# A change to a kernel

A Trainium2 kernel in raw Bass. Each change is traced through the code before it is run; then its result is given, and at the end why.

## The kernel

This version passes the check below. Parts that the changes do not touch are left out, as marked.

~~~python
from contextlib import ExitStack
import concourse.bass as bass
from concourse import mybir
ALU = mybir.AluOpType
ACT = mybir.ActivationFunctionType
AXX = mybir.AxisListType.X
F32 = mybir.dt.float32
F32R = mybir.dt.float32r
BF16 = mybir.dt.bfloat16
I32 = mybir.dt.int32
U32 = mybir.dt.uint32
ds = bass.ds
P = 128
LN_EPS = 1e-5
CAPACITY_FACTOR = 1.25
TOP_K = 2
GN = 8
GROUPS = P // GN
CPG = 3
WINDOWS = ((0, 6), (2, 8), (5, 8))
ROWS = GROUPS * CPG
STEPS = 4
SG = GROUPS // STEPS
SC = SG * CPG
SEGS = 2
ROUNDS = 4
RUNS = 8 * ROUNDS
U = 9
PARTS = ((0, 3), (3, 6), (6, 9))
RANGE = 48
def edge_columns(E):
    assert RANGE % (2 * SC) == 0
    return -(-(-(-E // P)) // RANGE) * RANGE
def padded_edges(E):
    return P * edge_columns(E) + max(P * U, edge_columns(E))
def gnn_ffn_kernel(nc, a, out, E):
    x, src, dst, pairs = a["x"], a["src"], a["dst"], a["pairs"]
    N, D = out.shape
    NX, _, F = a["W1"].shape
    T = -(-N // P)
    REST = N - (T - 1) * P
    KD, KF = D // P, F // P
    COLS = edge_columns(E)
    EDGES = P * COLS
    KEYS = GN * T
    SHIFT = 9
    THIRD = (1 << SHIFT) // CPG + 1
    assert all(r // CPG == r * THIRD >> SHIFT for r in range(ROWS))
    MID = KEYS // 2
    WIN = [(lo * T, hi * T) for lo, hi in WINDOWS]
    WIN_AT = [sum(hi - lo for lo, hi in WIN[:j]) * SG for j in range(CPG + 1)]
    HSTEPS = COLS // SC
    SEG = COLS // SEGS
    POS_BITS = SEG.bit_length()
    LOW_BITS = 6
    RSTEPS = -(-SEGS * RUNS // (2 * SC)) * 2
    NRANGE = COLS // RANGE
    BATCH = P * U
    MAXB = -(-EDGES // BATCH) + 1
    BIG = float(EDGES)
    CAP = float(-(-N * CAPACITY_FACTOR // NX))
    GT = 3
    NG = (T - 1) // GT
    CF = TOP_K * KF
    assert T % 2 == 1 and T == NG * GT + 1 and NG % 2 == 0
    assert T * P << POS_BITS < 1 << 24 and COLS % SEGS == 0 and SEG < 1 << (LOW_BITS + 8)
    assert HSTEPS % 2 == 0 and STEPS % 2 == 0 and KEYS <= 512 and MID <= 256
    assert WIN[0][0] == 0 and WIN[1][1] == WIN[2][1] == KEYS and WIN[1][0] <= WIN[0][1]
    x1_dram = nc.dram_tensor("x1_dram", (T * P, D), F32, kind="Internal").ap()
    starts_dram = nc.dram_tensor("starts_dram", (T, GROUPS), I32, kind="Internal").ap()
    h_table = nc.dram_tensor("h_table", (T * P, 2 * D), F32, kind="Internal").ap()
    with ExitStack() as ctx:
        def sb(name, shape, dt=F32):
            return ctx.enter_context(nc.sbuf_tensor(name, shape, dt))
        def sem(name):
            return ctx.enter_context(nc.semaphore(name))
        ident = sb("ident", [P, P])
        ident_r = sb("ident_r", [P, P], F32R)
        iota = sb("iota", [P, P])
        iota_src = sb("iota_src", [P, P, SC], BF16)
        iota_key = sb("iota_key", [P, KEYS, SG], BF16)
        order = sb("order", [ROWS, ROWS], BF16)
        ones = sb("ones", [P, P])
        zero = sb("zero", [P, P])
        dinv = sb("dinv", [P, T])
        eps = sb("eps", [P, 1])
# ... lines 87 to 91 left out
        W = sb("W", [P, KD, D])
# ... lines 93 to 95 left out
        before = sb("before", [T, T])
# ... lines 97 to 123 left out
        neg_mean = sb("neg_mean", [P, T])
        xsq = sb("xsq", [P, T])
# ... lines 126 to 129 left out
        rstd = sb("rstd", [P, T])
        shift = sb("shift", [P, T])
        stats = sb("stats", [P, 6])
        xin = sb("xin", [P, 2, D])
        x1 = sb("x1", [P, 2, D])
        zst = sb("zst", [P, 2, D])
# ... lines 136 to 145 left out
        WORD = 4
        TAB_AT = nc.sbuf_usable_end - (T * 2 * D + 2 * P * T) * WORD
        TAB_AT -= TAB_AT % 64
        ADJ_AT = TAB_AT + T * 2 * D * WORD
        REGION_END = ADJ_AT + 2 * P * T * WORD
        assert nc.sbuf_base <= TAB_AT, (nc.sbuf_base, TAB_AT)
        def tenants(at, end=REGION_END):
            place_at = [at]
            def take(name, shape, dt=F32):
                size = 2 if dt == BF16 else WORD
                for n in shape[1:]:
                    size *= n
                t = nc.alloc_sbuf_tensor_at(name, shape, dt, offset=place_at[0])
                place_at[0] += -(-size // 64) * 64
                assert place_at[0] <= end
                return t
            return take
        tab = tenants(TAB_AT)("tab", [P, T, 2 * D], F32R)
        room = tenants(ADJ_AT)
        adj = [room(f"adj{k}", [P, P * T], F32R) for k in range(2)]
        xs = tenants(ADJ_AT)("xs", [P, T, D])
        room = tenants(TAB_AT, ADJ_AT)
# ... lines 168 to 173 left out
        runs_i = room("runs_i", [P, SEGS, RUNS + 1], I32)
        run_pos = room("run_pos", [P, SEGS, RUNS + 1], I32)
        run_int = [room(f"run_int{i}", [P, SEGS, RUNS], I32) for i in range(6)]
        run_val = room("run_val", [P, 4, RSTEPS * SC], BF16)
        low_i = room("low_i", [P, COLS], I32)
        high_i = room("high_i", [P, COLS], I32)
        low7 = room("low7", [P, COLS], BF16)
        high = room("high", [P, COLS], BF16)
        unused = room("unused", [P, T, D], BF16)
        xn, xnT = x1, zst
        room = tenants(ADJ_AT)
        rows = room("rows", [P, U, 2 * D])
        onehot = room("onehot", [P, U, P])
        dst_gen = room("dst_gen", [P, COLS], I32)
        hit = room("hit", [P, T, NRANGE])
        cand = room("cand", [P, T, NRANGE])
        gmin, gmax, gpos = (room(n, [P, NRANGE]) for n in ("gmin", "gmax", "gpos"))
        lim = room("lim", [P, 2, T])
        span = room("span", [T, 4])
# ... lines 193 to 199 left out
        room = tenants(TAB_AT)
# ... lines 201 to 216 left out
        banks = [ctx.enter_context(nc.psum_tensor(f"bank{i}", [P, 512], F32)) for i in range(8)]
        h_ps, turn_ps, deg = banks[0:2], banks[2:4], banks[4]
        cum_ps, off_ps, flag_ps = banks[5], banks[6], banks[7]
        adj_ps, acc, zsum, rt_ps = banks[0:SG], banks[4:6], banks[6], banks[7]
        edge_ps = banks[7][:, 0:2 * ROWS]
        lim_ps = banks[0:2]
        table_ps = [banks[2][0:1, 128 * k:128 * k + T] for k in range(3)]
        zt_ps, h1_ps, y_ps = banks[0:2], banks[2:6], banks[6:8]
        held = sem("held")
        consts = sem("consts")
        x_parts = [(0, 12), (12, 24), (24, 36), (36, T)]
        x_in = [sem(f"x_in{i}") for i in range(len(x_parts))]
        edges_in = sem("edges_in")
        weights_in = sem("weights_in")
        dve_pro = sem("dve_pro")
        xstat = sem("xstat")
        sd_made = sem("sd_made")
        xn_ready = sem("xn_ready")
        xn_turned = sem("xn_turned")
        xnT_ready = sem("xnT_ready")
# ... lines 237 to 250 left out
        lo_made = sem("lo_made")
# ... lines 252 to 305 left out
        res_free = sem("res_free")
        N_CONSTS = 20 + CPG
        N_WEIGHTS = 16 * 7
        EPI = 8
        NORM = 4
        PREP = 2
        ROUTE_IX, ROUTE_W, ROUTE_WTS, ROUTE_W1, ROUTE_END = 18, 23, 24, 26, 29
        MARKS = 9
        FOUND = MARKS + SEGS * (2 * ROUNDS - 1) + 2
        DEG = FOUND + 12 + 2
        DINV = DEG + 1
        CUM = DINV + 11
        RSTD = CUM + 2
        STARTS = CUM + 1
        G_LIM, G_SPAN = 9, 15
        block = ctx.enter_context(nc.Block())
        def hold(eng, semaphore, value):
            eng.wait_ge(semaphore, value)
            eng.sem_inc(held, 1)
        def tile(buf, t):
            return buf[:, ds(t, 1), :].rearrange("p o d -> p (o d)")
        def is_dense(eng):
            eng.wait_ge(flag_ready, 1)
            return eng.value_load(flag[0:1, 0:1], min_val=0, max_val=EDGES + 4 * T * GROUPS) == 0
        def by_runs(eng):
            eng.wait_ge(runs_flag_ready, 1)
            return eng.value_load(runs_flag[0:1, 0:1], min_val=0, max_val=EDGES + P * SEGS) == 0
        def block_edges(eng, d):
            return (eng.value_load(table[0:1, 0, ds(d, 1)], min_val=0, max_val=EDGES),
                    eng.value_load(table[0:1, 1, ds(d, 1)], min_val=1, max_val=MAXB),
                    eng.value_load(table[0:1, 2, ds(d, 1)], min_val=0, max_val=MAXB * T))
        def x1_group(g, n):
            return x1_dram[ds(g * (GT * P), n * P), :].rearrange("(t p) d -> p t d", p=P)
        @block.sync
        def _(sp):
# ... lines 341 to 344 left out
            for i, (lo, hi) in enumerate(x_parts):
                sp.dma_start(xs[:, lo:hi, :], x[lo * P:hi * P, :].rearrange("(t p) d -> p t d", p=P)).then_inc(x_in[i], 16)
            sp.dma_start(W[:, :, :], a["W"].rearrange("(k p) n -> p k n", p=P)).then_inc(weights_in, 16)
            sp.dma_start(Wr[:, :, :], a["Wr"].rearrange("(k p) n -> p k n", p=P)).then_inc(weights_in, 16)
            sp.dma_start(br[:, :], a["br"].rearrange("(o n) -> o n", o=1)).then_inc(weights_in, 16)
            for buf, name in ((bias_bc, "b"), (slope_bc, "prelu_a"), (gamma_bc, "gamma"), (beta_bc, "beta")):
                sp.dma_start(buf[:, :], a[name].rearrange("(o n) -> o n", o=1).to_broadcast([P, D])).then_inc(weights_in, 16)
            sp.wait_ge(dve_pro, STARTS)
            sp.dma_start(starts_dram[:, :], starts[:, :]).then_inc(starts_out, 16)
            sp.wait_ge(starts_out, 16)
# ... lines 355 to 357 left out
                def load_edges(d, k):
                    hold(sp, raw_free, d + 1)
                    for g in range(GROUPS):
                        e = nc.s_assert_within(sp.value_load(starts_row[0:1, ds(d * GROUPS + g, 1)]), 0, EDGES,
                                               skip_runtime_bounds_check_because="counts of edges sum to at most all of them")
                        sp.dma_start(raw[g * CPG:(g + 1) * CPG, k, :, :].rearrange("j p s -> j (p s)"),
                                     pairs[ds(e, P * CPG), :].rearrange("(j p) s -> j (p s)", j=CPG)).then_inc(raw_in[k], 16)
# ... lines 365 to 368 left out
            with sp.Else():
                sp.wait_ge(lo_made, T + 2)
                sp.dma_start(dst_gen[:, :], dst[0:EDGES].rearrange("(p c) -> p c", p=P)).then_inc(g_dst_in, 16)
                sp.dma_start(h_table.rearrange("(t p) d -> p t d", p=P), tab[:, :, :].bitcast(F32)).then_inc(h_stored, 16)
                sp.wait_ge(table_ready, 1)
                with sp.Fori(0, T) as d:
                    start, n, first = block_edges(sp, d)
                    with sp.Fori(0, n) as j:
                        b = first + j
                        at = nc.s_assert_within(start + j * BATCH, 0, EDGES, skip_runtime_bounds_check_because="a block's last batch starts before its last edge")
                        def edges(t, lo, hi):
                            return t[ds(at, BATCH)].rearrange("(p u) -> p u", u=U)[:, lo:hi]
                        for h, (lo, hi) in enumerate(PARTS):
                            sp.wait_ge(slot_free, b * U + hi)
                            sp.dma_start(src_ix[h][:, :], edges(src, lo, hi)).then_inc(src_in[h], 16)
                            if h == 0:
                                sp.wait_ge(dst_free, b + 1)
# ... lines 386 to 396 left out
            def store(t, kk, n):
                sp.wait_ge(done, t * 2 + (2 * GT * 2 + 2))
                sp.dma_start(out[ds(t * P, n), :], res[0:n, kk, :]).then_inc(res_stored, 16)
                sp.wait_ge(res_stored, t * 16 + 16)
                sp.sem_inc(res_free, 1)
# ... lines 402 to 406 left out
        def _(pool):
# ... lines 408 to 431 left out
            def load_tile(d, k):
                g.dma_start(xin[:, k, :], x[ds(d * P, P), :]).then_inc(tile_in[k], 16)
            pool.sem_inc(low_biased, 1)
            pool.sem_inc(zsum_done, 2)
            g.memset(zacc[:, :], 0.0).then_inc(zacc_clear, 1)
            pool.wait_ge(zacc_clear, 1)
            def add_bias(d):
                hold(pool, low_kept, d + 3)
                pool.wait_ge(epi, d * EPI + (EPI + 1))
                g.tensor_tensor(low_b[:, :], low[:, :], bias_bc[:, :], ALU.add).then_inc(low_biased, 1)
            def store_x1(d, k):
                hold(pool, epi, d * EPI + (2 * EPI + 4))
                g.dma_start(x1_dram[ds(d * P, P), :], x1[:, k, :]).then_inc(x1_stored[k], 16)
            def finish_x1(k, stored):
                hold(pool, x1_stored[k], stored)
                pool.sem_inc(x1_out, 1)
            def add_z(d, k, n):
                hold(pool, zsum_done, d + 2)
                pool.wait_ge(epi, d * EPI + 3 * EPI)
                g.tensor_tensor(zacc[0:n, :], zacc[0:n, :], zst[0:n, k, :], ALU.add).then_inc(zsum_done, 1)
            with pool.If(is_dense(pool)):
                def ends(d, k, turn, ahead=True):
                    add_bias(d)
                    add_z(d - 1, 1 - k, P)
                    store_x1(d, k)
                    if ahead:
                        load_tile(d + 2, k)
                    finish_x1(k, turn * 16 + 16)
                load_tile(0, 0)
                load_tile(1, 1)
                add_bias(0)
                store_x1(0, 0)
                load_tile(2, 0)
                finish_x1(0, 16)
                with pool.Fori(0, T // 2 - 1) as i:
                    ends(i * 2 + 1, 1, i)
                    ends(i * 2 + 2, 0, i + 1)
                ends(T - 2, 1, T // 2 - 1, False)
                ends(T - 1, 0, T // 2, False)
                add_z(T - 1, 0, REST)
            with pool.Else():
                pool.wait_ge(lo_made, T + 2)
                for buf, pattern, m in ((gpos, [[RANGE, NRANGE]], COLS), (block_node, [[P, T]], 0), (batch_starts, [[BATCH, MAXB]], 0)):
                    g.iota(buf[:, :], pattern, base=0, channel_multiplier=m, allow_small_or_imprecise_dtypes=True).then_inc(g_consts, 1)
# ... lines 476 to 498 left out
            def bc(row, n):
                return row[:, :].rearrange("p (o d) -> p o d", o=1).to_broadcast([P, n, D])
            def prepare(gr, k, n, ahead):
                hold(pool, done, gr * (2 * GT) + 2 * GT)
                hold(pool, z_made, gr * GT + n)
                g.tensor_tensor(zb[:, k, 0:n, :], zf[:, k, 0:n, :], bc(b2w, n), ALU.add).then_inc(prep, 1)
                g.tensor_tensor(x1b[:, k, 0:n, :], x1f[:, k, 0:n, :], bc(beta_bc, n), ALU.add).then_inc(prep, 1)
                if ahead:
                    hold(pool, prep, gr * PREP + 3 * PREP)
                    g.dma_start(x1f[:, k, 0:ahead, :], x1_group(gr + 2, ahead)).then_inc(x1_in[k], 16)
            def power(t):
                hold(pool, norm, t * NORM + 3 * NORM)
                g.tensor_tensor(rstdf[:, ds(t, 1)], vare[:, ds(t, 1)], neg_half[:, :], ALU.pow).then_inc(pow_ready, 1)
# ... lines 512 to 517 left out
            def powers_and_next(gr, k, n, ahead):
                for m in range(GT):
                    power(gr * GT + m)
                prepare(gr + 2, k, n, ahead)
# ... lines 522 to 530 left out
        def _(dve):
            v = nc.vector
            pro = [0]
            def step(ins):
                pro[0] += 1
                ins.then_inc(dve_pro, 1)
            def settled():
                dve.wait_ge(dve_pro, pro[0])
            dve.sem_inc(raw_free, 2)
            dve.sem_inc(epi, 2 * EPI)
# ... lines 541 to 591 left out
            settled()
            v.tensor_copy(ident_r[:, :], ident[:, :]).then_inc(consts, 1)
            v.tensor_scalar(first_key[:, :], block_key[:, :], row_key[:, :], None, ALU.add).then_inc(decoded, 1)
            dve.wait_ge(runs_checked, 1)
            v.tensor_copy(runs_flag[:, :], flag_ps[0:1, 8:9]).then_inc(runs_flag_ready, 1)
            def one_hot(hot, numbers, values):
                n, c = hot.shape[1], hot.shape[2]
                return v.tensor_tensor(hot, numbers, values.rearrange("p (o c) -> p o c", o=1).to_broadcast([P, n, c]), ALU.is_equal)
            with dve.If(by_runs(dve)):
                def run_step(c, k):
                    cols = ds(c * SC, SC)
                    dve.wait_ge(counted, c + 1)
                    one_hot(hot_run[k][:, 2], iota_src[:, 0:T, :], run_val[:, 1, cols]).then_inc(run_hit, 1)
                    one_hot(hot_src[:, k, :, :], iota_src[:, :, :], run_val[:, 0, cols]).then_inc(ones_ready, 1)
                    dve.wait_ge(run_hit, c + 1)
                    for i in range(2):
                        v.tensor_tensor(hot_run[k][:, i], hot_run[k][:, 2],
                                        run_val[:, 2 + i, cols].rearrange("p (o c) -> p o c", o=1).to_broadcast([P, T, SC]), ALU.mult).then_inc(ones_ready, 1)
                with dve.Fori(0, RSTEPS // 2) as i:
                    run_step(i * 2, 0)
                    run_step(i * 2 + 1, 1)
            with dve.Else():
                def degree_step(c, k):
                    dve.wait_ge(counted, c + 1)
                    one_hot(hot_src[:, k, :, :], iota_src[:, :, :], low7[:, ds(c * SC, SC)]).then_inc(ones_ready, 1)
                    one_hot(hot_blk[k], iota_src[:, 0:T, :], high[:, ds(c * SC, SC)]).then_inc(ones_ready, 1)
                v.tensor_scalar(low_i[:, :], dst_all[:, 0:COLS], P - 1, None, ALU.bitwise_and).then_inc(gen_hist, 1)
                v.tensor_scalar(high_i[:, :], dst_all[:, 0:COLS], P.bit_length() - 1, None, ALU.logical_shift_right).then_inc(gen_hist, 1)
                dve.wait_ge(gen_hist, 2)
                v.tensor_copy(low7[:, :], low_i[:, :]).then_inc(gen_hist, 1)
                v.tensor_copy(high[:, :], high_i[:, :]).then_inc(gen_hist, 1)
                dve.wait_ge(gen_hist, 4)
                with dve.Fori(0, HSTEPS // 2) as i:
                    degree_step(i * 2, 0)
                    degree_step(i * 2 + 1, 1)
            dve.wait_ge(deg_ready, 1)
            step(v.tensor_copy(deg_sb[:, :], deg[:, 0:T]))
            settled()
            step(v.tensor_tensor(deg_sb[:, :], deg_sb[:, :], deg[:, T:2 * T], ALU.add))
            assert pro[0] == DEG
            dve.wait_ge(sd_made, 1)
            step(v.reciprocal(dinv[:, :], sd[:, :]))
            assert pro[0] == DINV
            dve.wait_ge(cum_made, 1)
            step(v.tensor_copy(cum[:, :], cum_ps[0:T, 0:4 * GROUPS + 1]))
# ... lines 637 to 648 left out
            assert pro[0] == STARTS
            v.tensor_copy(flag[:, :], flag_ps[0:1, 0:1]).then_inc(flag_ready, 1)
            dve.sem_inc(lo_made, 2)
            dve.wait_ge(sd_made, 2)
            step(v.reciprocal(rstd[:, :], sd1[:, :]))
            assert pro[0] == RSTD
            settled()
            def normalise(t, k):
                dve.wait_ge(xn_turned, t + 1)
                v.tensor_scalar(xn[:, k, :], tile(xs, t), neg_mean[:, ds(t, 1)], rstd[:, ds(t, 1)], ALU.add, ALU.mult).then_inc(xn_ready, 1)
            def low_part(t, k):
                dve.wait_ge(hi_made, t + 1)
                v.scalar_tensor_tensor(out=tile(tab, t)[:, D:2 * D], in0=h_ps[k][:, 0:D], scalar=dinv[:, ds(t, 1)],
                                       in1=tile(tab, t)[:, 0:D].bitcast(F32), op0=ALU.mult, op1=ALU.subtract).then_inc(lo_made, 1)
            normalise(0, 0)
            normalise(1, 1)
            with dve.Fori(0, T // 2 - 1) as i:
                for k in range(2):
                    normalise(i * 2 + (k + 2), k)
                    low_part(i * 2 + k, k)
            normalise(T - 1, 0)
            for t in range(T - 3, T):
                low_part(t, t % 2)
            dve.wait_ge(lo_made, T + 2)
            dve.wait_ge(weights_in, N_WEIGHTS)
            def x1_sum(d, k, alone):
                e = d * EPI + 2 * EPI
                dve.wait_ge(epi, e)
                dve.wait_ge(acc_ready, d + 1)
                dve.wait_ge(low_biased, d + 2)
                v.scalar_tensor_tensor(out=agg[:, :], in0=acc[k][:, 0:D], scalar=dinv[:, ds(d, 1)], in1=low_b[:, :],
                                       op0=ALU.mult, op1=ALU.add).then_inc(epi, 1)
                dve.wait_ge(epi, e + 1)
                v.scalar_tensor_tensor(out=neg[:, :], in0=agg[:, :], scalar=0.0, in1=slope_bc[:, :], op0=ALU.min, op1=ALU.mult).then_inc(epi, 1)
                dve.wait_ge(epi, e + 2)
                v.scalar_tensor_tensor(out=agg[:, :], in0=agg[:, :], scalar=0.0, in1=neg[:, :], op0=ALU.max, op1=ALU.add).then_inc(epi, 1)
            def x1_stats(d, k, alone, loaded):
                e = d * EPI + 2 * EPI
                dve.wait_ge(epi, e + 3)
                dve.wait_ge(tile_in[k], loaded)
                dve.wait_ge(x1_out, d + (1 + alone))
                v.tensor_tensor(x1[:, k, :], xin[:, k, :], agg[:, :], ALU.add).then_inc(epi, 1)
                hold(dve, epi, e + 4)
                v.bn_stats(stats[:, :], x1[:, k, :]).then_inc(epi, 1)
                hold(dve, epi, e + 5)
                v.bn_aggr(mvb[:, :], stats[:, :]).then_inc(epi, 1)
            def x1_norm(d, k, alone):
                e = d * EPI + 2 * EPI
                hold(dve, sd2_made, d * 2 + 2)
                v.reciprocal(rstd[:, ds(d, 1)], sd[:, 0:1]).then_inc(epi, 1)
                dve.wait_ge(epi, e + 7)
                dve.wait_ge(zsum_done, d + (1 + alone))
                v.tensor_scalar(zst[:, k, :], x1[:, k, :], mvb[:, 0:1], rstd[:, ds(d, 1)], ALU.subtract, ALU.mult).then_inc(epi, 1)
            with dve.If(is_dense(dve)):
                def decode(b, k, loaded):
                    source, target = raw[:, k, :, 0], raw[:, k, :, 1]
                    dve.wait_ge(raw_in[k], loaded)
                    v.tensor_scalar(blk_i[:, :], source, P.bit_length() - 1, None, ALU.logical_shift_right).then_inc(decoded, 1)
                    dve.wait_ge(decoded, b * 4 + 2)
                    dve.wait_ge(edges_turned, b + 1)
                    v.scalar_tensor_tensor(out=place_row[:, :], in0=blk_i[:, :], scalar=float(-P), in1=source, op0=ALU.mult, op1=ALU.add).then_inc(decoded, 1)
                    v.scalar_tensor_tensor(out=wide[:, :], in0=target, scalar=float(T), in1=blk_i[:, :], op0=ALU.mult, op1=ALU.add).then_inc(decoded, 1)
                    dve.wait_ge(decoded, b * 4 + 4)
                    dve.sem_inc(raw_free, 1)
                    v.tensor_scalar(key_row[:, :], wide[:, :], first_key[:, ds(b, 1)], float(MID), ALU.add, ALU.min).then_inc(decoded, 1)
                def hot_step(b, k, s):
                    kk = s % 2
                    if s == 0:
                        dve.wait_ge(turned_kept, b + 1)
                    dve.wait_ge(bank_ready, b * (STEPS * SG) + (s + 1) * SG)
                    v.tensor_tensor(hot_src[:, kk, :, :].rearrange("p n (j c) -> p n j c", j=CPG), iota_src[:, :, :].rearrange("p n (j c) -> p n j c", j=CPG),
                                    turned[:, k, 0, :].rearrange("p (o j g) -> p o j g", o=1, j=CPG)[:, :, :, s * SG:(s + 1) * SG].to_broadcast([P, P, CPG, SG]),
                                    ALU.is_equal).then_inc(hot_ready, 1)
                    for j, (lo, hi) in enumerate(WIN):
                        at = j * GROUPS + s * SG
                        one_hot(hot_win[kk][j], iota_key[:, lo:hi, :], turned[:, k, 1, at:at + SG]).then_inc(hot_ready, 1)
                def rows_of(b, k, turn, ends, following=True):
                    hot_step(b, k, 0)
# ... lines 727 to 737 left out
                PER = 16 * GROUPS
# ... lines 739 to 752 left out
            with dve.Else():
                gs = [0]
                def gstep(ins):
                    gs[0] += 1
                    ins.then_inc(g_pro, 1)
                def gsettled():
                    dve.wait_ge(g_pro, gs[0])
                shape = [P, T, NRANGE]
                def over_blocks(r):
                    return r[:, :].rearrange("p (o g) -> p o g", o=1).to_broadcast(shape)
# ... lines 763 to 798 left out
                with dve.Fori(0, T) as d:
                    _, n, first = block_edges(dve, d)
                    with dve.Fori(0, n) as j:
# ... lines 802 to 807 left out
                        for u in range(U):
                            dve.wait_ge(slot_free, b * U + (u + 1))
                            v.tensor_scalar(onehot[:, u, :], iota[:, :], dst_loc[:, u:u + 1], None, ALU.is_equal).then_inc(onehot_ready, 1)
                    x1_sum(d, 0, 1)
                    x1_stats(d, 0, 1, d * 16 + 16)
                    x1_norm(d, 0, 1)
            dve.wait_ge(epi, (T + 2) * EPI)
            v.scalar_tensor_tensor(out=shift[:, :], in0=mean[:, :], scalar=-1.0, in1=rstd[:, :], op0=ALU.mult, op1=ALU.mult).then_inc(shift_ready, 1)
            rs = [0]
            def rstep(ins):
                rs[0] += 1
                ins.then_inc(rt, 1)
            def rsettled():
                dve.wait_ge(rt, rs[0])
            def row(i, n=NX):
                return route[0:1, i, 0:n]
            def softmax(out_row, in_row, n, acts):
                rstep(v.tensor_reduce(row(8, 1), in_row, AXX, ALU.max))
                rsettled()
                rstep(v.tensor_scalar(row(9, n), in_row, row(8, 1), None, ALU.subtract))
                dve.wait_ge(rt_act, acts)
                rstep(v.tensor_reduce(row(8, 1), row(10, n), AXX, ALU.add))
                rsettled()
                rstep(v.reciprocal(row(8, 1), row(8, 1)))
                rsettled()
                rstep(v.tensor_scalar(out_row, row(10, n), row(8, 1), None, ALU.mult))
                rsettled()
# ... lines 835 to 858 left out
            def split_z(g, k, n):
                for q in range(KD):
                    dve.wait_ge(zh_kept, g * KD + (KD + q + 1))
                    v.tensor_tensor(zTl[:, k, q, 0:n], zt_ps[q][:, 0:n], zTh[:, k, q, 0:n].bitcast(F32), ALU.subtract).then_inc(zl_kept, 1)
            def split_g(g, k, n):
                for c in range(CF):
                    dve.wait_ge(g_made, g * (2 * CF) + (2 * c + 10))
                    v.tensor_tensor(gl[:, k, c, 0:n], gf[:, c % 2, 0:n], gh[:, k, c, 0:n].bitcast(F32), ALU.subtract).then_inc(gl_made, 1)
            def out_stats(g, k, m):
# ... lines 868 to 871 left out
                dve.wait_ge(done, t * 2 + (2 * GT + 2))
                v.tensor_tensor(pre[:, m, :], y_ps[(k * GT + m) % 2][:, 0:D], zb[:, k, m, :], ALU.add).then_inc(norm, 1)
                hold(dve, norm, e + 1)
                v.bn_stats(stf[:, m, :], pre[:, m, :]).then_inc(norm, 1)
                hold(dve, norm, e + 2)
                v.bn_aggr(mvf[:, m, :], stf[:, m, :]).then_inc(norm, 1)
                dve.wait_ge(norm, e + 3)
                v.tensor_scalar(vare[:, ds(t, 1)], mvf[:, m, 1:2], LN_EPS, None, ALU.add).then_inc(norm, 1)
            def out_end(g, k, m):
                t = g * GT + m
                v.scalar_tensor_tensor(out=pre[:, m, :], in0=pre[:, m, :], scalar=mvf[:, m, 0:1], in1=gamma_bc[:, :],
                                       op0=ALU.subtract, op1=ALU.mult).then_inc(done, 1)
                dve.wait_ge(pow_ready, t + 1)
                dve.wait_ge(done, t * 2 + (4 * GT + 1))
                dve.wait_ge(prep, g * PREP + (2 * PREP + 2))
                dve.wait_ge(res_free, t + 1)
                v.scalar_tensor_tensor(out=res[:, (k * GT + m) % 2, :], in0=pre[:, m, :], scalar=rstdf[:, ds(t, 1)], in1=x1b[:, k, m, :],
                                       op0=ALU.mult, op1=ALU.add).then_inc(done, 1)
            def output(g, k, n):
                out_stats(g, k, 0)
                for m in range(1, n):
                    out_stats(g, k, m)
                    out_end(g, k, m - 1)
                out_end(g, k, n - 1)
# ... lines 896 to 921 left out
        def _(act):
# ... lines 923 to 925 left out
            act.sem_inc(zh_kept, KD)
            act.sem_inc(g_made, 8)
            act.wait_ge(consts, N_CONSTS)
            xs_done = [0]
            def xstep(ins):
                xs_done[0] += 1
                ins.then_inc(xstat, 1)
            def xsettled():
                act.wait_ge(xstat, xs_done[0])
            for i, (lo, hi) in enumerate(x_parts):
                act.wait_ge(x_in[i], 16)
                for t in range(lo, hi):
                    xstep(s.activation(unused[:, t, :], xs[:, t, :], ACT.Copy, accum_out=xsum[:, t:t + 1]))
                xsettled()
                xstep(s.activation(neg_mean[:, lo:hi], xsum[:, lo:hi], ACT.Copy, scale=-1.0 / D))
                xsettled()
                for t in range(lo, hi):
                    xstep(s.activation(unused[:, t, :], xs[:, t, :], ACT.Square, bias=neg_mean[:, t:t + 1], accum_out=xsq[:, t:t + 1]))
            xsettled()
            act.wait_ge(dve_pro, DEG)
            s.activation(sd[:, :], deg_sb[:, :], ACT.Sqrt, bias=ones[:, 0:1]).then_inc(sd_made, 1)
            s.activation(sd1[:, :], xsq[:, :], ACT.Sqrt, scale=1.0 / D, bias=eps[:, :]).then_inc(sd_made, 1)
            act.wait_ge(dve_pro, DINV)
            def keep_xnT(t, k):
                act.wait_ge(xn_turned, t + 3)
                s.copy(xnT[:, k, :], turn_ps[k][:, 0:D]).then_inc(xnT_ready, 1)
            def keep_h(t, k):
                act.wait_ge(h_made, t + 1)
                s.activation(tile(tab, t)[:, 0:D], h_ps[k][:, 0:D], ACT.Copy, scale=dinv[:, ds(t, 1)]).then_inc(hi_made, 1)
            keep_xnT(0, 0)
            with act.Fori(0, T // 2) as i:
                for k in range(2):
                    keep_xnT(i * 2 + (k + 1), 1 - k)
                    keep_h(i * 2 + k, k)
            keep_h(T - 1, 0)
            act.wait_ge(lo_made, T + 2)
            def keep_low(d, k):
                act.wait_ge(acc_ready, d + 1)
                act.wait_ge(low_biased, d + 1)
                s.activation(low[:, :], acc[k][:, D:2 * D], ACT.Copy, scale=dinv[:, ds(d, 1)]).then_inc(low_kept, 1)
            def deviation(d):
                act.wait_ge(epi, d * EPI + (2 * EPI + 6))
                s.copy(mean[:, ds(d, 1)], mvb[:, 0:1]).then_inc(sd2_made, 1)
                s.activation(sd[:, 0:1], mvb[:, 1:2], ACT.Sqrt, bias=eps[:, :]).then_inc(sd2_made, 1)
            with act.If(is_dense(act)):
                def keep_edges(b, k):
                    act.wait_ge(edges_turned, b + 2)
                    s.copy(turned[:, k, :, :].rearrange("p v r -> p (v r)"), edge_ps).then_inc(turned_kept, 1)
                def keep_counts(b, k, s_):
                    for j in range(SG):
                        act.wait_ge(bank_ready, b * (STEPS * SG) + (s_ * SG + j + 1 + 2 * SG))
                        at = (s_ * SG + j) * KEYS
                        s.copy(adj[k][:, at:at + KEYS], adj_ps[j][:, 0:KEYS]).then_inc(bank_kept, 1)
                def counts(b, k, ends, following=True):
                    if ends > 1:
                        deviation(b - 3)
                    if ends:
                        keep_low(b - 2, k)
                    for s_ in range(STEPS):
                        keep_counts(b, k, s_)
                        if s_ == 1 and following:
                            keep_edges(b + 1, 1 - k)
# ... lines 988 to 1007 left out
            def normalise_again(g, k, n, loaded):
                act.wait_ge(x1_in[k], loaded)
                act.wait_ge(z_turned, g + 1)
                act.wait_ge(prep, g * PREP + PREP)
                for m in range(n):
                    t = g * GT + m
                    s.activation(zf[:, k, m, :], x1f[:, k, m, :], ACT.Identity, scale=rstd[:, ds(t, 1)], bias=shift[:, ds(t, 1)]).then_inc(z_made, 1)
            def keep_z(g, k, n):
                act.wait_ge(z_turned, g + 3)
                for q in range(KD):
                    s.copy(zTh[:, k, q, 0:n], zt_ps[q][:, 0:n]).then_inc(zh_kept, 1)
            def gelus(g, k, n, tiles):
                for c in tiles:
                    if c == 0:
                        act.wait_ge(y_made, g * GT + GT)
                    act.wait_ge(h1_made, g * CF + (c + 1))
                    bias = b1e[:, c // KF, c % KF:c % KF + 1]
                    s.activation(gh[:, k, c, 0:n], h1_ps[c % 4][:, 0:n], ACT.Gelu, bias=bias).then_inc(g_made, 1)
                    act.wait_ge(gl_made, g * CF + (c + 1))
                    s.activation(gf[:, c % 2, 0:n], h1_ps[c % 4][:, 0:n], ACT.Gelu, bias=bias).then_inc(g_made, 1)
# ... lines 1028 to 1049 left out
                    keep_z(i * 2 + (k + 2), k, GT * P)
            gelus(NG - 1, 1, GT * P, range(half))
            normalise_again(NG, 0, 1, (NG // 2 + 1) * 16)
            gelus(NG - 1, 1, GT * P, range(half, CF))
            keep_z(NG, 0, P)
            gelus(NG, 0, P, range(CF))
        @block.tensor
        def _(pe):
            mm = nc.tensor.matmul
            pe.sem_inc(xn_turned, 2)
            pe.sem_inc(counted, 2)
            pe.sem_inc(bank_ready, 2 * SG)
            pe.sem_inc(slot_free, U)
            pe.sem_inc(edges_turned, 1)
            pe.sem_inc(z_turned, 2)
            pe.sem_inc(y_made, 2 * GT)
            pe.wait_ge(consts, N_CONSTS + 1)
            pe.wait_ge(dve_pro, FOUND)
            for i, col in enumerate([unsorted[:, :]] + [overfull[:, i:i + 1] for i in range(SEGS)]):
                last = mm(flag_ps[0:1, 8:9], col, ones[:, 0:1], start=(i == 0), stop=(i == SEGS))
# ... lines 1070 to 1072 left out
                def count_runs(c, k):
                    pe.wait_ge(ones_ready, c * 3 + 3)
                    rows_ = hot_run[k].rearrange("p v n c -> p (v n) c")
                    for q in range(SC):
                        last = mm(deg[:, 0:2 * T], hot_src[:, k, :, q], rows_[:, 0:2 * T, q], start=False, stop=True, skip_group_check=True)
                    last.then_inc(counted, 1)
# ... lines 1079 to 1083 left out
                def count(c, k):
                    pe.wait_ge(ones_ready, c * 2 + 2)
                    for q in range(SC):
                        last = mm(deg[:, 0:T], hot_src[:, k, :, q], hot_blk[k][:, :, q], start=False, stop=True, skip_group_check=True)
                    last.then_inc(counted, 1)
# ... lines 1089 to 1091 left out
                pe.wait_ge(counted, HSTEPS + 2)
            pe.sem_inc(deg_ready, 1)
            pe.wait_ge(dve_pro, DEG)
            mm(cum_ps[0:T, 0:4 * GROUPS + 1], deg_sb[:, :], below[:, :], start=True, stop=True).then_inc(cum_made, 1)
            pe.wait_ge(dve_pro, CUM)
            mm(flag_ps[0:1, 0:1], unsorted[:, :], ones[:, 0:1], start=True, stop=False)
            for i in range(4):
                mm(flag_ps[0:1, 0:1], lost[:, i:i + 1], ones[0:T, 0:1], start=False, stop=(i == 3))
            mm(off_ps[0:T, 0:GROUPS], before[:, :], total[:, :], start=True, stop=True).then_inc(off_made, 1)
            def turn_x(t, k):
                pe.wait_ge(xn_ready, t + 1)
                for q in range(KD):
                    last = nc.tensor.transpose(turn_ps[k][:, q * P:(q + 1) * P], xn[:, k, q * P:(q + 1) * P], ident[:, :])
                last.then_inc(xn_turned, 1)
            def make_h(t, k):
                pe.wait_ge(xnT_ready, t + 1)
                pe.wait_ge(lo_made, t + 1)
                for q in range(KD):
                    last = mm(h_ps[k][:, 0:D], xnT[:, k, q * P:(q + 1) * P], W[:, q, :], start=(q == 0), stop=(q == KD - 1))
                last.then_inc(h_made, 1)
            pe.wait_ge(weights_in, N_WEIGHTS)
            turn_x(0, 0)
            with pe.Fori(0, T // 2) as i:
                for k in range(2):
                    turn_x(i * 2 + (k + 1), 1 - k)
                    make_h(i * 2 + k, k)
            make_h(T - 1, 0)
            def add_loop(d, k):
                pe.wait_ge(low_kept, d + 1)
                pe.wait_ge(epi, d * EPI + 1)
                return mm(acc[k][:, :], ident_r[:, :], tile(tab, d), start=True, stop=True)
            pe.wait_ge(lo_made, T + 2)
            pe.wait_ge(flag_ready, 1)
            with pe.If(is_dense(pe)):
                def turn_edges(b, first=False):
                    pe.wait_ge(decoded, b * 4 + 5)
                    if not first:
                        pe.wait_ge(turned_kept, b)
                    for i, row in enumerate((place_row, key_row)):
                        last = mm(edge_ps[:, i * ROWS:(i + 1) * ROWS], row[:, :], order[:, :], start=True, stop=True)
                    last.then_inc(edges_turned, 1)
                def count_edges(b, s):
                    kk = s % 2
                    pe.wait_ge(hot_ready, b * ((1 + CPG) * STEPS) + (1 + CPG) * (s + 1))
                    for g in range(SG):
                        pe.wait_ge(bank_kept, b * (STEPS * SG) + (s * SG + g + 1))
                        for j, (lo, hi) in enumerate(WIN):
                            last = mm(adj_ps[g][:, lo:hi], hot_src[:, kk, :, j * SG + g], hot_win[kk][j][:, :, g],
                                      start=(j == 0), stop=True, skip_group_check=True)
                        last.then_inc(bank_ready, 1)
                def add_rows(k, lo, hi):
                    nodes = adj[k][:, :].rearrange("p (n q) -> p n q", q=T)
                    for q in range(lo, hi):
                        last = mm(acc[k][:, :], nodes[:, :, q], tab[:, q, :], start=False, stop=True, skip_group_check=True)
                    if hi == T:
                        last.then_inc(acc_ready, 1)
                cuts = [T * s // STEPS for s in range(STEPS + 1)]
                def window(d, k, following, after):
                    for s in range(STEPS):
                        if following:
                            count_edges(d + 1, s)
                        if s == 1 and after:
                            turn_edges(d + 2)
                        if s == 0:
                            pe.wait_ge(bank_kept, d * (STEPS * SG) + (STEPS * SG + SG))
                            add_loop(d, k)
                        add_rows(k, cuts[s], cuts[s + 1])
# ... lines 1159 to 1200 left out
            def turn_z(g, k, n):
                pe.wait_ge(z_made, g * GT + n)
                pe.wait_ge(zh_kept, g * KD + KD)
                pe.wait_ge(zl_kept, g * KD + KD)
                for m in range(n):
                    for q in range(KD):
                        last = nc.tensor.transpose(zt_ps[q][:, m * P:(m + 1) * P], zf[:, k, m, q * P:(q + 1) * P], ident[:, :])
                last.then_inc(z_turned, 1)
            def hidden(g, k, n):
                pe.wait_ge(zl_kept, g * KD + 2 * KD)
                for e in range(TOP_K):
                    for f in range(KF):
                        c = e * KF + f
                        pe.wait_ge(g_made, g * (2 * CF) + (2 * c + 2))
                        terms = [(w, z, q) for q in range(KD) for w, z in ((W1h, zTh), (W1h, zTl), (W1l, zTh))]
                        for i, (w, z, q) in enumerate(terms):
                            last = mm(h1_ps[c % 4][:, 0:n], w[:, e, q, f * P:(f + 1) * P], z[:, k, q, 0:n],
                                      start=(i == 0), stop=(i == len(terms) - 1))
                        last.then_inc(h1_made, 1)
            def output(g, k, n):
                pe.wait_ge(rt, ROUTE_END)
                pe.wait_ge(gl_made, g * CF + (CF + 2))
                for m in range(n):
                    pe.wait_ge(norm, (g * GT + m) * NORM + 1)
                    terms = [(x_, w, c) for c in range(CF) for x_, w in ((gh, W2h), (gh, W2l), (gl, W2h))]
                    for i, (x_, w, c) in enumerate(terms):
                        last = mm(y_ps[(k * GT + m) % 2][:, 0:D], x_[:, k, c, m * P:(m + 1) * P], w[:, c // KF, c % KF, :],
                                  start=(i == 0), stop=(i == len(terms) - 1))
                    last.then_inc(y_made, 1)
# ... lines 1230 to 1246 left out
INPUTS = {"x": "x", "src": "src", "dst": "dst", "L0_gnn_W": "W", "L0_gnn_b": "b", "L0_gnn_prelu_a": "prelu_a",
          "L0_ffn_Wr": "Wr", "L0_ffn_br": "br", "L0_ffn_W1": "W1", "L0_ffn_b1": "b1", "L0_ffn_W2": "W2",
          "L0_ffn_b2": "b2", "L0_ffn_gamma": "gamma", "L0_ffn_beta": "beta"}
def kernel(**inputs):
# ... lines 1251 to 1268 left out
    for short, v in laid_out.items():
        arrays[f"in_{short}"] = v
        args[short] = nc.dram_tensor(f"in_{short}", v.shape, mybir.dt.from_np(v.dtype), kind="ExternalInput").ap()
    out = nc.dram_tensor("out_0", inputs["x"].shape, F32, kind="ExternalOutput").ap()
# ... lines 1273 to 1276 left out
~~~

## The check

Each version is built for the chip and then run in the instruction-level simulator with its race detector on. The run must end, and the outputs must be finite and agree with the reference within bounds. A version can fail by a data race, a semaphore race, a deadlock, NaN or inf, wrong values, a read of memory that it has not written, or a refusal by the build. The simulator fills memory that was never written with NaN and refuses most reads of bytes that still belong to an earlier tile.

## Change 1, to the kernel above

~~~diff
--- before.py
+++ after.py
@@ -62,7 +62,7 @@
     GT = 3
     NG = (T - 1) // GT
     CF = TOP_K * KF
-    assert T % 2 == 1 and T == NG * GT + 1 and NG % 2 == 0
+    assert T % 4 == 1 and T == NG * GT + 1 and NG % 2 == 0
     assert T * P << POS_BITS < 1 << 24 and COLS % SEGS == 0 and SEG < 1 << (LOW_BITS + 8)
     assert HSTEPS % 2 == 0 and STEPS % 2 == 0 and KEYS <= 512 and MID <= 256
     assert WIN[0][0] == 0 and WIN[1][1] == WIN[2][1] == KEYS and WIN[1][0] <= WIN[0][1]
@@ -74,6 +74,7 @@
             return ctx.enter_context(nc.sbuf_tensor(name, shape, dt))
         def sem(name):
             return ctx.enter_context(nc.semaphore(name))
+        x_parts = [(0, 12), (12, 24), (24, 36), (36, T)]
         ident = sb("ident", [P, P])
         ident_r = sb("ident_r", [P, P], F32R)
         iota = sb("iota", [P, P])
@@ -180,7 +181,10 @@
         low7 = room("low7", [P, COLS], BF16)
         high = room("high", [P, COLS], BF16)
         unused = room("unused", [P, T, D], BF16)
-        xn, xnT = x1, zst
+        xstats = room("xstats", [P, x_parts[-1][1] - x_parts[-1][0], 6])
+        xmv = room("xmv", [P, x_parts[-1][1] - x_parts[-1][0], 2])
+        xn = [x1[:, 0, :], x1[:, 1, :], xin[:, 0, :], xin[:, 1, :]]
+        xnT = zst
         room = tenants(ADJ_AT)
         rows = room("rows", [P, U, 2 * D])
         onehot = room("onehot", [P, U, P])
@@ -224,7 +228,6 @@
         zt_ps, h1_ps, y_ps = banks[0:2], banks[2:6], banks[6:8]
         held = sem("held")
         consts = sem("consts")
-        x_parts = [(0, 12), (12, 24), (24, 36), (36, T)]
         x_in = [sem(f"x_in{i}") for i in range(len(x_parts))]
         edges_in = sem("edges_in")
         weights_in = sem("weights_in")
@@ -312,7 +315,8 @@
         ROUTE_IX, ROUTE_W, ROUTE_WTS, ROUTE_W1, ROUTE_END = 18, 23, 24, 26, 29
         MARKS = 9
         FOUND = MARKS + SEGS * (2 * ROUNDS - 1) + 2
-        DEG = FOUND + 12 + 2
+        XSTAT = FOUND + 12 + 2 * (x_parts[-1][1] - x_parts[-1][0]) + 2
+        DEG = XSTAT + 2
         DINV = DEG + 1
         CUM = DINV + 11
         RSTD = CUM + 2
@@ -624,6 +628,17 @@
                 with dve.Fori(0, HSTEPS // 2) as i:
                     degree_step(i * 2, 0)
                     degree_step(i * 2 + 1, 1)
+            lo, hi = x_parts[-1]
+            dve.wait_ge(x_in[-1], 16)
+            for t in range(lo, hi):
+                step(v.bn_stats(xstats[:, t - lo, :], xs[:, t, :]))
+            settled()
+            for t in range(lo, hi):
+                step(v.bn_aggr(xmv[:, t - lo, :], xstats[:, t - lo, :]))
+            settled()
+            step(v.tensor_scalar(neg_mean[:, lo:hi], xmv[:, :, 0], -1.0, None, ALU.mult))
+            step(v.tensor_scalar(xsq[:, lo:hi], xmv[:, :, 1], float(D), None, ALU.mult))
+            assert pro[0] == XSTAT
             dve.wait_ge(deg_ready, 1)
             step(v.tensor_copy(deg_sb[:, :], deg[:, 0:T]))
             settled()
@@ -655,19 +670,19 @@
             settled()
             def normalise(t, k):
                 dve.wait_ge(xn_turned, t + 1)
-                v.tensor_scalar(xn[:, k, :], tile(xs, t), neg_mean[:, ds(t, 1)], rstd[:, ds(t, 1)], ALU.add, ALU.mult).then_inc(xn_ready, 1)
+                v.tensor_scalar(xn[k], tile(xs, t), neg_mean[:, ds(t, 1)], rstd[:, ds(t, 1)], ALU.add, ALU.mult).then_inc(xn_ready, 1)
             def low_part(t, k):
                 dve.wait_ge(hi_made, t + 1)
                 v.scalar_tensor_tensor(out=tile(tab, t)[:, D:2 * D], in0=h_ps[k][:, 0:D], scalar=dinv[:, ds(t, 1)],
                                        in1=tile(tab, t)[:, 0:D].bitcast(F32), op0=ALU.mult, op1=ALU.subtract).then_inc(lo_made, 1)
-            normalise(0, 0)
-            normalise(1, 1)
-            with dve.Fori(0, T // 2 - 1) as i:
-                for k in range(2):
-                    normalise(i * 2 + (k + 2), k)
-                    low_part(i * 2 + k, k)
+            for t in range(4):
+                normalise(t, t)
+            with dve.Fori(0, T // 4 - 1) as i:
+                for m in range(4):
+                    normalise(i * 4 + (m + 4), m)
+                    low_part(i * 4 + m, m % 2)
             normalise(T - 1, 0)
-            for t in range(T - 3, T):
+            for t in range(T - 5, T):
                 low_part(t, t % 2)
             dve.wait_ge(lo_made, T + 2)
             dve.wait_ge(weights_in, N_WEIGHTS)
@@ -932,7 +947,7 @@
                 ins.then_inc(xstat, 1)
             def xsettled():
                 act.wait_ge(xstat, xs_done[0])
-            for i, (lo, hi) in enumerate(x_parts):
+            for i, (lo, hi) in enumerate(x_parts[:-1]):
                 act.wait_ge(x_in[i], 16)
                 for t in range(lo, hi):
                     xstep(s.activation(unused[:, t, :], xs[:, t, :], ACT.Copy, accum_out=xsum[:, t:t + 1]))
@@ -944,19 +959,20 @@
             xsettled()
             act.wait_ge(dve_pro, DEG)
             s.activation(sd[:, :], deg_sb[:, :], ACT.Sqrt, bias=ones[:, 0:1]).then_inc(sd_made, 1)
+            act.wait_ge(dve_pro, XSTAT)
             s.activation(sd1[:, :], xsq[:, :], ACT.Sqrt, scale=1.0 / D, bias=eps[:, :]).then_inc(sd_made, 1)
             act.wait_ge(dve_pro, DINV)
             def keep_xnT(t, k):
-                act.wait_ge(xn_turned, t + 3)
+                act.wait_ge(xn_turned, t + 5)
                 s.copy(xnT[:, k, :], turn_ps[k][:, 0:D]).then_inc(xnT_ready, 1)
             def keep_h(t, k):
                 act.wait_ge(h_made, t + 1)
                 s.activation(tile(tab, t)[:, 0:D], h_ps[k][:, 0:D], ACT.Copy, scale=dinv[:, ds(t, 1)]).then_inc(hi_made, 1)
             keep_xnT(0, 0)
-            with act.Fori(0, T // 2) as i:
-                for k in range(2):
-                    keep_xnT(i * 2 + (k + 1), 1 - k)
-                    keep_h(i * 2 + k, k)
+            with act.Fori(0, T // 4) as i:
+                for m in range(4):
+                    keep_xnT(i * 4 + (m + 1), (m + 1) % 2)
+                    keep_h(i * 4 + m, m % 2)
             keep_h(T - 1, 0)
             act.wait_ge(lo_made, T + 2)
             def keep_low(d, k):
@@ -1056,7 +1072,7 @@
         @block.tensor
         def _(pe):
             mm = nc.tensor.matmul
-            pe.sem_inc(xn_turned, 2)
+            pe.sem_inc(xn_turned, 4)
             pe.sem_inc(counted, 2)
             pe.sem_inc(bank_ready, 2 * SG)
             pe.sem_inc(slot_free, U)
@@ -1098,10 +1114,10 @@
             for i in range(4):
                 mm(flag_ps[0:1, 0:1], lost[:, i:i + 1], ones[0:T, 0:1], start=False, stop=(i == 3))
             mm(off_ps[0:T, 0:GROUPS], before[:, :], total[:, :], start=True, stop=True).then_inc(off_made, 1)
-            def turn_x(t, k):
+            def turn_x(t, m):
                 pe.wait_ge(xn_ready, t + 1)
                 for q in range(KD):
-                    last = nc.tensor.transpose(turn_ps[k][:, q * P:(q + 1) * P], xn[:, k, q * P:(q + 1) * P], ident[:, :])
+                    last = nc.tensor.transpose(turn_ps[m % 2][:, q * P:(q + 1) * P], xn[m][:, q * P:(q + 1) * P], ident[:, :])
                 last.then_inc(xn_turned, 1)
             def make_h(t, k):
                 pe.wait_ge(xnT_ready, t + 1)
@@ -1111,10 +1127,10 @@
                 last.then_inc(h_made, 1)
             pe.wait_ge(weights_in, N_WEIGHTS)
             turn_x(0, 0)
-            with pe.Fori(0, T // 2) as i:
-                for k in range(2):
-                    turn_x(i * 2 + (k + 1), 1 - k)
-                    make_h(i * 2 + k, k)
+            with pe.Fori(0, T // 4) as i:
+                for m in range(4):
+                    turn_x(i * 4 + (m + 1), (m + 1) % 4)
+                    make_h(i * 4 + m, m % 2)
             make_h(T - 1, 0)
             def add_loop(d, k):
                 pe.wait_ge(low_kept, d + 1)
~~~

### Trace

1. Hunks in order.
- The assert on T becomes `T % 4 == 1`.
- `x_parts` moves ahead of the buffers.
- `xstats` and `xmv` are new in the room at TAB_AT. `xn` becomes four slices: x1[:,0], x1[:,1], xin[:,0], xin[:,1]. `xnT` stays `zst`.
- `XSTAT` is a new milestone of `dve_pro`, and DEG becomes XSTAT + 2.
- DVE gains bn_stats, bn_aggr and two scalings for the last x part, writing `neg_mean` and `xsq` columns 36:T.
- DVE normalise runs four tiles ahead, the loop does four per trip, and the tail is T-5..T-1.
- ACT drops the last x part, waits for XSTAT, uses `t + 5`, and loops by four.
- PE pre-increments `xn_turned` by 4, and turn_x takes m with `xn[m]` and `turn_ps[m % 2]`.

2. Is the new assert met? T is odd, T = 3·NG + 1 with NG even, and T > 36. KEYS = 8T ≤ 512 gives T ≤ 64. The candidates are 37, 43, 49, 55 and 61, of which 37, 49 and 61 satisfy T % 4 == 1. N is not printed, so this cannot be decided from the text. T = 49 makes the last part 13 tiles, in line with the other parts of 12, and is used below.

3. Do the `dve_pro` counts add up? Before the change, DEG = FOUND + 12 + 2, the 2 being the copy of `deg` and the add, so the count before them is FOUND + 12. The new block adds 13 + 13 + 2 = 28 and XSTAT = FOUND + 12 + 2·13 + 2 = FOUND + 40. `assert pro[0] == XSTAT` holds, and DEG = XSTAT + 2 follows. DINV, CUM and RSTD are relative to DEG.

4. Are the new statistics right and ordered? `dve.wait_ge(x_in[-1], 16)` covers the read of xs. The first `settled()` separates bn_stats from bn_aggr, and the second separates bn_aggr from the scalings. bn_aggr gives mean and variance, as `mvb[:, 0:1]` and `mvb[:, 1:2]` are used elsewhere. Thus `neg_mean` = -mean and `xsq` = D·variance, which `scale=1.0 / D` with eps turns into the deviation. ACT writes columns 0:36 and DVE 36:49, so they are disjoint. ACT reads xsq after both its own `xsettled()` and `act.wait_ge(dve_pro, XSTAT)`. DVE later waits `sd_made` 2, which follows ACT's own writes of neg_mean. This part closes.

5. Who owns the bytes of xstats and xmv? They take 13·6·4 = 312 bytes, placed as 320, and 104 bytes, placed as 128: 448 together. The room total includes left-out tenants and cannot be formed; `take` asserts it. Tab overlays them, but its first write is keep_h, after `act.wait_ge(dve_pro, DINV)`, and DINV comes after the reads of xmv. No conflict follows there.

6. Can the four-deep xn ring run over itself? xn_turned starts at 4. normalise(0..3) wait for 1..4 and pass. normalise(4, 0) waits for 5, hence transpose 0 complete, so slice 0 is free. At the last trip i = 10, normalise(47, 3) waits for 48, hence transpose 43. normalise(48, 0) waits for 49, hence transpose 44, which used slice 0. On PE, turn_x(0, 0) is followed by i = 0: tiles 1, 2, 3, 4 with m = 1, 2, 3, 0. At i = 11 tile 48 gets index 0. The slices match.

7. Do the two-deep rings behind it still hold? keep_xnT(t) waits for t + 5 = 4 + (t + 1), so transpose t is done. PE issues turn_x(t) after make_h(t-2), which waited `xnT_ready` t - 1, so turn_ps of t - 2 was copied. ACT issues keep_xnT(t) after keep_h(t-2), which waited for h_made t - 1, so xnT is free. make_h(t) waits `lo_made` t + 1, seeded with 2, so low_part(t-2) has finished with h_ps.

8. Is there a cycle between DVE and PE? DVE runs normalise(4) before low_part(0); this needs only transpose 0, which needs only xn_ready 1. normalise(7) needs transpose 3. PE reaches turn_x(3) after make_h(1), whose wait is lo_made 2, present from the start. make_h(2) needs low_part(0), issued right after normalise(4). In the middle, normalise(t+4) needs transpose t, ahead of make_h(t). The loop's 11 trips do low parts 0..43 and the tail does 44..48. No cycle appears, and `lo_made` reaches T + 2 = 51.

9. Who else touches the moved buffers? For x1, Pool's `store_x1` holds on `epi` and DVE's x1_stats comes after the lo_made wait. For xin, the writer is Pool: `g.dma_start(xin[:, k, :], x[ds(d * P, P), :])` in load_tile. What holds the first calls back? In the dense branch the printed sequence is the memset of zacc, `pool.wait_ge(zacc_clear, 1)`, `with pool.If(is_dense(pool))`, then `load_tile(0, 0)` and `load_tile(1, 1)` with no wait between.

10. is_dense waits only for `flag_ready` 1. DVE raises it with `v.tensor_copy(flag[:, :], ...)`, which stands before `dve.sem_inc(lo_made, 2)`, the reciprocal of sd1, and every normalise. Thus once the flag is up, Pool may issue DMA writes of xin[:,0] and xin[:,1] while DVE runs normalise(2, 2) and normalise(3, 3) into those same bytes and PE transposes them. normalise waits only `xn_turned`, turn_x only `xn_ready`; neither involves `tile_in`. The first DVE wait on `tile_in` is in x1_stats, long after.

11. Could another wait order it? In the Else branch Pool has `pool.wait_ge(lo_made, T + 2)` first, so that path is covered. The dense path has none. Pool's lines before load_tile are partly left out; a wait on lo_made T + 2 there would make the Else wait redundant, and no changed line adds one. Before the change xin had no user in the normalise phase, so the early load was harmless.

12. What values would result? The DMA of tile 0 can land before normalise(2), after which xin[:,0] is overwritten by normalised tiles 2, 6, ..., 46. x1_stats(0, 0, ...) would then add normalised data in place of x. If it lands later it spoils a tile being transposed. Either way the accesses are unordered: the Trainium skill's overview says engines run in parallel unless a semaphore orders them. The values are a consequence of the race.

13. Weighing. Counts, rings and statistics hold. T's remainder and the left-out room total are unproven build risks. The fault met on any schedule of the dense path is the unordered pair: Pool's `load_tile(0, 0)` / `load_tile(1, 1)` against DVE writes and PE reads of `xn[2]` and `xn[3]`. The branch taken depends on edge data not printed; if the general branch runs, its lo_made wait hides the fault. The forecast is a data race on xin, reported before any comparison of outputs.

Verdict before the run: it fails with a data race (chance of passing: 7 in 100).

### Result

The version failed with a data race.

~~~text
RaceCondition: Single-core race (core 0)
WRITE(xin) without proper synchronization with prior op WRITE(xin) which is DVE instruction #112, but this WRITE is only synchronized with DVE instructions through #108. The current op is SDMA packets on SWDGE queue 0 (qPoolDynamic) engines 0,1,2,3,4,5,6,7,8,9,10,11,12,13,14,15 (#0 on engine 0).
Prior Instruction I-1890 : DVE TensorScalarPtr wait:S[xn_turned]>=3 out=[dt.float32@xin_set:[[512, 128], [1, 256]]] in=[dt.float32@xs_52_set+512:[[12544, 128], [1, 256]], dt.float32@neg_mean_set+2:[[49, 128], [1, 1]], dt.float32@rstd_set+2:[[49, 128], [1, 1]]] op0=AluOpType.add reverse0=False op1=AluOpType.mult reverse1=False apply_transpose=False is_tensor_scalar_addr=False is_scalar_tensor_tensor=False is_tensor_tensor_scan=False negate_second_output=False  update:S[xn_ready]++1
Current Instruction I-950 :  PL DMACopy out=[dt.float32@xin_set:[[512, 128], [1, 256]]] in=[dt.float32@in_x_set:[[256, 128], [1, 256]]] queue=qPoolDynamic mode=Copy oob_is_err=True cce_op=AluOpType.bypass single_packet=False ant_dge_precooked=False  update:S[tile_in0]+=16
~~~

## Trying a fix

Step 10 found it: I-950 is `load_tile(0, 0)` (`tile_in0`), and I-1890, DVE #112 with `xn_turned` >= 3, is `normalise(2, 2)`. Pool is ordered only through #108. Dense Pool needs the Else branch's wait on `lo_made`, ahead of both first loads.

~~~diff
--- before.py
+++ after.py
@@ -462,4 +462,5 @@
                         load_tile(d + 2, k)
                     finish_x1(k, turn * 16 + 16)
+                pool.wait_ge(lo_made, T + 2)
                 load_tile(0, 0)
                 load_tile(1, 1)
~~~

`lo_made` reaches T + 2 = 51 only after `low_part(48, 0)`, hence after every normalise on DVE and, through `hi_made`, `h_made` and `xnT_ready`, after every transpose. Both halves of `xin` are then free. No printed step of the normalise phase needs Pool's dense work, so a cycle is unlikely, and no count or space changes. The remaining risk is a fault that the race hid, perhaps among left-out users of the new room. Chance of passing: 88 in 100.

The patched version passed the check.

The run confirms that the added wait closes the race in the simulator; the patched version was not run on a chip. It cures the fault with somewhat more order than needed: `xin` is free after the transposes of tiles 46 and 47, so a wait for `xn_turned` at T + 3 would do by the printed lines. The overlap of the first loads with the remaining low parts is given up.

## Why change 1 failed

The deciding rule comes from the Trainium skill's architecture overview: engines run in parallel unless a semaphore orders them. Before the change `xn` was `x1` alone, so neither `normalise` nor `turn_x` touched `xin`, and Pool's early load met no other access to it in that phase. A chip could be harmed too: the load can be overwritten by normalised tiles, or can spoil one awaiting its transpose (not run).

The trace in hindsight. Steps 9 and 10 decided it, and both hold. Step 12 puts its second case too flatly: a load that lands after the last transpose out of its half of `xin` spoils nothing.

The message settles T = 49, which step 2 had assumed, and so the remainder test; the build accepted the room total that step 5 could not form. It also settles step 13's doubt about the branch. Step 11 inferred that the left-out Pool lines hold no covering wait, and the message confirms it. The `xn[3]` pair with `load_tile(1, 1)` is not in the message, but the added wait precedes that load too in the patched version.

To carry over. When a change lends an existing buffer to an earlier phase, find the buffer's first original write on every queue and branch, and check that it is ordered after the last borrowed write and read; here one branch had such a wait and the other did not.
